# A change to a kernel

A Trainium2 kernel in raw Bass. Each change is traced through the code before it is run; then its result is given, and at the end why.

## The inputs

From the reference program:

~~~python
kernel_name = 'mk_xattn_seq_d1_seqx_r4_a8b0ba'
_drawn_inputs = setup_inputs
def setup_inputs(seed: int=0):
    np.random.seed(seed)
    _w = jnp.asarray
    def _rec_inputs():
        import jax
        import jax.numpy as jnp
        _rk = jax.random.key(seed)
        x = -0.0003929 + 0.9999 * jax.random.normal(jax.random.fold_in(_rk, 1), (1, 2048, 256), jnp.float32)
        _lenS = 2048 - jax.random.randint(jax.random.fold_in(_rk, 7), (1,), 0, max(1, 2048 // 4) + 1, jnp.int32)
        _lenS2 = 1601 - jax.random.randint(jax.random.fold_in(_rk, 8), (1,), 0, max(1, 1601 // 4) + 1, jnp.int32)
        _ctx_1024P = jax.random.normal(jax.random.fold_in(_rk, 11), (1, 16, 256), jnp.float32)
        _ctx_1024c = jax.random.dirichlet(jax.random.fold_in(_rk, 511), 0.3 * jnp.ones((16,), jnp.float32), (1, 1601))
        _ctx_1024t = jnp.einsum('bsk,bkd->bsd', _ctx_1024c, _ctx_1024P)
        _ctx_1024t = _ctx_1024t * jax.lax.rsqrt(jnp.mean(jnp.square(_ctx_1024t)) + 1e-12) * 0.953939
        ctx_1024 = 0.000227908 + 0.99994 * (_ctx_1024t + 0.3 * jax.random.normal(jax.random.fold_in(_rk, 611), (1, 1601, 256), jnp.float32))
        itok_BxS_0_255 = jax.random.randint(jax.random.fold_in(_rk, 12), (1, 2048), 0, 64, jnp.int32)
        return (x, ctx_1024, itok_BxS_0_255)
    x, ctx_1024, itok_BxS_0_255 = _rec_inputs()
    def _L0_xattn_setup():
        import jax, jax.numpy as jnp
        import numpy as np
        import math
        EPS_RMS = 1.1920929e-07
        EPS_DEN = 1e-06
        def rmsnorm(x, gamma):
            ms = jnp.mean(x * x, axis=-1, keepdims=True)
            return x * jax.lax.rsqrt(ms + EPS_RMS) * gamma
        key = jax.random.key(seed)
        ks = jax.random.split(key, 8)
        B, T, K, D = (4, 1024, 64, 256)
        x_tokens = jax.random.normal(ks[0], (B, T, D), dtype=jnp.float32)
        ctx = jax.random.normal(ks[1], (B, K, D), dtype=jnp.float32)
        idx = jnp.sort(jax.random.randint(ks[2], (B, T), 0, K), axis=-1)
        s = 1.0 / math.sqrt(D)
        Wq = jax.random.normal(ks[3], (D, D), dtype=jnp.float32) * s
        Wk = jax.random.normal(ks[4], (D, D), dtype=jnp.float32) * s
        Wv = jax.random.normal(ks[5], (D, D), dtype=jnp.float32) * s
        Wo = jax.random.normal(ks[6], (D, D), dtype=jnp.float32) * s
        return {'x_tokens': x_tokens, 'ctx': ctx, 'ctx_index_per_token': idx, 'gamma_q': jnp.ones((D,), jnp.float32), 'gamma_kv': jnp.ones((D,), jnp.float32), 'Wq': Wq, 'Wk': Wk, 'Wv': Wv, 'Wo': Wo}
    _L0_xattn_all = _L0_xattn_setup()
    _L0_xattn_in = {k: v for k, v in _L0_xattn_all.items() if k in ('gamma_q', 'gamma_kv', 'Wq', 'Wk', 'Wv', 'Wo')}
    del _L0_xattn_all
    return {'x': x, 'ctx_1024': ctx_1024, 'itok_BxS_0_255': itok_BxS_0_255, 'L0_xattn_gamma_q': _L0_xattn_in['gamma_q'], 'L0_xattn_gamma_kv': _L0_xattn_in['gamma_kv'], 'L0_xattn_Wq': _L0_xattn_in['Wq'], 'L0_xattn_Wk': _L0_xattn_in['Wk'], 'L0_xattn_Wv': _L0_xattn_in['Wv'], 'L0_xattn_Wo': _L0_xattn_in['Wo']}
def setup_inputs(seed=0):
    import zlib
    import numpy as np
    out = dict(_drawn_inputs(seed))
    spreads = {'L0_xattn_gamma_q': (1.0, 0.2), 'L0_xattn_gamma_kv': (1.0, 0.2)}
    factors = {}
    for name, (base, spread) in spreads.items():
        noise = np.random.default_rng([zlib.crc32(name.encode()), seed]).standard_normal(out[name].shape)
        drawn = base * np.exp(spread * noise) if base else spread * noise
        out[name] = jnp.asarray(drawn.astype(out[name].dtype))
    for name, factor in factors.items():
        out[name] = (out[name] * factor).astype(out[name].dtype)
    return out
~~~

## The kernel

This version passes the check below. Parts that the changes do not touch are left out, as marked.

~~~python
from contextlib import ExitStack
import numpy as np
import concourse.bass as bass
from concourse import mybir
F32 = mybir.dt.float32
F32R = mybir.dt.float32r
I32 = mybir.dt.int32
ALU = mybir.AluOpType
ACT = mybir.ActivationFunctionType
AX_X = mybir.AxisListType.X
P = 128
EPS_RMS = 1.1920929e-07
EPS_DEN = 1e-06
HEADS = 16
NEIGHBOURS = 3
KEYS = 1601
HALF = P // 2
BLOCKS = -(-(KEYS + 1) // HALF)
ALIAS = BLOCKS * HALF - 1
ROWS = BLOCKS * HALF + 2
def local_attention(nc, x, x_t, ctx, ctx_t, index_row, index_cols, gamma_q, gamma_kv, wq_t, wkv_t, wo_t, y):
    T, D = x.shape
    HD = D // HEADS
    C = D // P
    PAIR = 2 * P
    PAIRS = T // PAIR
    LAST = PAIRS - 1
    ND = NEIGHBOURS * D
    G = 2 * ND
    NH = 2 * NEIGHBOURS * HEADS
    BOUND = EPS_DEN * HD
    SQUARE_SCALE = (BOUND / D) ** 0.5
    with ExitStack() as stack:
        def sb(name, shape, dt=F32):
            return stack.enter_context(nc.sbuf_tensor(name, shape, dt))
        def sem(name):
            return stack.enter_context(nc.semaphore(name))
        wq = sb("wq", [P, C, D])
        wkv = sb("wkv", [P, C, 2 * D])
        wo = sb("wo", [P, C, D])
# ... lines 41 to 46 stand in the diff
        key_half = sb("key_half", [P, 1])
        key = sb("key", [P, 1])
        off_centre = sb("off_centre", [P, T // P])
        reach_part = sb("reach_part", [P, 1])
        reach_max = sb("reach_max", [1, 1])
        beyond = sb("beyond", [1, 1], I32)
        cx = sb("cx", [P, NEIGHBOURS, D])
# ... lines 54 to 68 stand in the diff
        bound = sb("bound", [P, T // P])
        onehot = sb("onehot", [P, T], F32R)
        q = sb("q", [P, 2, 2, D])
        prod = sb("prod", [P, G])
# ... lines 73 to 78 left out
        weight_n = sb("weight_n", [P, 2, NH])
        wv = sb("wv", [P, 2, G])
        part = sb("part", [P, 2, D])
# ... lines 82 to 92 stand in the diff
        ps_v = stack.enter_context(nc.psum_tensor("ps_v", [P, G], F32))
        ps_qy = stack.enter_context(nc.psum_tensor("ps_qy", [P, 2, D], F32))
        ps_t = stack.enter_context(nc.psum_tensor("ps_t", [P, C, PAIR], F32))
        in_index_part = sem("in_index_part")
        in_cx = sem("in_cx")
        in_cx_t = sem("in_cx_t")
        in_index = sem("in_index")
        in_index_rest = sem("in_index_rest")
        in_k = sem("in_k")
        in_v = sem("in_v")
        in_q = sem("in_q")
# ... lines 104 to 109 stand in the diff
        key_half_ready = sem("key_half_ready")
        key_ready = sem("key_ready")
        off_centre_ready = sem("off_centre_ready")
        part_max_ready = sem("part_max_ready")
        part_max_turned = sem("part_max_turned")
        max_ready = sem("max_ready")
        beyond_ready = sem("beyond_ready")
        wq_ready = sem("wq_ready")
# ... lines 118 to 132 stand in the diff
        bound_ready = sem("bound_ready")
        k_picked = sem("k_picked")
        v_picked = sem("v_picked")
# ... lines 136 to 143 left out
        v_weighed = sem("v_weighed")
# ... lines 145 to 147 left out
        turned_copied = sem("turned_copied")
        y_ready = sem("y_ready")
# ... lines 150 to 154 left out
        last_turned_copied = [sem("last_turned_copied_0"), sem("last_turned_copied_1")]
        last_y_ready = sem("last_y_ready")
        last_finished = sem("last_finished")
        far_in = sem("far_in")
# ... lines 159 to 190 stand in the diff
        x_t_tiles = x_t.rearrange("(c p) t -> p c t", p=P)
# ... lines 192 to 210 stand in the diff
            sp.dma_start(wq[:], wq_t.rearrange("(c p) n -> p c n", p=P)).then_inc(in_q, 16)
            def load(p):
                if p >= 2:
                    sp.wait_ge(in_x[p % 2], 32 * (p // 2))
                    sp.wait_ge(q_ready, p - 1)
                sp.dma_start(xt[:, p % 2], x_t_tiles[:, :, p * PAIR:(p + 1) * PAIR]).then_inc(in_x[p % 2], 16)
                sp.dma_start(xs[:, 2 * p:2 * p + 2], x_tiles[:, 2 * p:2 * p + 2]).then_inc(in_x[p % 2], 16)
            def store(p):
                sp.wait_ge(finished, p + 1)
                sp.dma_start(y_tiles[:, 2 * p:2 * p + 2], xs[:, 2 * p:2 * p + 2]).then_inc(stored, 16)
            load(0)
            sp.dma_start(wkv[:, :, D:2 * D], wkv_t_tiles[:, :, D:2 * D]).then_inc(in_v, 16)
            load(1)
            sp.dma_start(index_all[:, PAIR:T], index_row[:, PAIR:T].broadcast_to([P, T - PAIR])).then_inc(in_index_rest, 16)
            sp.dma_start(wo[:], wo_t.rearrange("(c p) n -> p c n", p=P)).then_inc(in_o, 16)
# ... lines 226 to 242 stand in the diff
                store(p)
            for a in range(2):
                sp.wait_ge(last_finished, a + 1)
                n = 2 * LAST + a
                sp.dma_start(y_tiles[:, n], xs[:, n]).then_inc(stored, 16)
            sp.wait_ge(stored, 16 * (PAIRS + 1))
        @block.scalar
# ... lines 250 to 282 stand in the diff
                    reach(act, bound_ready, n)
                    nc.scalar.activation(x_sq[:], xs[:, n], ACT.Square, scale=SQUARE_SCALE,
                                         accum_out=bound[:, n:n + 1]).then_inc(bound_ready, 1)
            def copy_q(p):
                act.wait_ge(q_ready, p + 1)
                reach(act, multiplied, p - 1)
                nc.scalar.activation(q[:, p % 2], ps_qy[:], ACT.Copy).then_inc(q_copied, 1)
            def copy_turned(p):
                act.wait_ge(turned, p + 1)
                reach(act, y_ready, p - 1)
                nc.scalar.activation(o_t[:, p % 2], ps_t[:], ACT.Copy).then_inc(turned_copied, 1)
            def copy_y(p):
                act.wait_ge(y_ready, p + 1)
                reach(act, finished, p - 1)
                nc.scalar.activation(y_sb[:, p % 2], ps_qy[:], ACT.Copy).then_inc(y_copied, 1)
            def weigh(p):
                act.wait_ge(scored, 2 * p + 2)
                reach(act, weighed, p)
                nc.scalar.activation(positive[:], score[:, p % 2], ACT.Relu).then_inc(clipped, 1)
# ... lines 302 to 311 stand in the diff
                if 1 <= p <= PAIRS:
                    weigh(p - 1)
                if p >= 4:
                    copy_y(p - 4)
                if 3 <= p <= LAST + 2:
                    copy_turned(p - 3)
                if p + 2 <= LAST:
# ... lines 319 to 359 stand in the diff
            nc.vector.tensor_reduce(reach_part[:], off_centre[:], AX_X, ALU.max,
                                    apply_absolute_value=True).then_inc(part_max_ready, 1)
            dve.wait_ge(key_int_ready, 1)
            nc.vector.tensor_scalar(key_half[:], key_int[:], float(HALF), -float(HALF), ALU.is_ge,
# ... lines 364 to 377 stand in the diff
                dve.wait_ge(in_index_rest, 16)
                dve.wait_ge(in_index, 16)
                nc.vector.memset(far_k[:], 0.0).then_inc(far_cleared, 1)
                nc.vector.memset(far_v[:], 0.0).then_inc(far_cleared, 1)
# ... lines 382 to 396 stand in the diff
                                                ALU.mult).then_inc(far_alias_ready, 1)
                        dve.wait_ge(far_alias_ready, (b - 1) * PAIRS + p + 1)
                        nc.vector.scalar_tensor_tensor(out=far_index[:], in0=pair_index, scalar=KEYS + 1.0,
                                                       in1=far_alias[:], op0=ALU.min, op1=ALU.add).then_inc(far_index_ready, 1)
                        dve.wait_ge(far_index_ready, (b - 1) * PAIRS + p + 1)
                        nc.vector.tensor_scalar(far_onehot[:], far_index[:], far_key[:, 0:1], None,
                                                ALU.is_equal).then_inc(far_onehot_ready, 1)
                        dve.wait_ge(far_picked, (b - 1) * PAIRS + p + 1)
                        for far, ps in ((far_k, ps_k), (far_v, ps_v)):
# ... lines 406 to 420 stand in the diff
                    if p <= LAST:
                        dve.wait_ge(k_picked, p + 1)
                        nc.vector.tensor_tensor(ps_k[:], ps_k[:], far_k[:, p], ALU.add).then_inc(far_k_joined, 1)
                        dve.wait_ge(far_k_joined, p + 1)
                    if p >= 2:
                        dve.wait_ge(v_picked, p - 1)
                        ps = values_bank(p - 2)
                        nc.vector.tensor_tensor(ps[:], ps[:], far_v[:, p - 2], ALU.add).then_inc(far_v_joined, 1)
                        dve.wait_ge(far_v_joined, p - 1)
            def multiply_keys(p):
                dve.wait_ge(k_picked, p + 1)
                dve.wait_ge(q_copied, p + 1)
                reach(dve, scored, 2 * p)
                nc.vector.tensor_tensor(prod[:].rearrange(by_pair, a=2, j=NEIGHBOURS),
                                        ps_k[:].rearrange(by_pair, a=2, j=NEIGHBOURS),
                                        q[:, p % 2].unsqueeze(2).to_broadcast([P, 2, NEIGHBOURS, D]),
                                        ALU.mult).then_inc(multiplied, 1)
            def sum_heads(p, a):
                dve.wait_ge(multiplied, p + 1)
                reach(dve, clipped, p - 1)
                nc.vector.tensor_reduce(score[:, p % 2, a * NH // 2:(a + 1) * NH // 2],
                                        prod[:, a * ND:(a + 1) * ND].rearrange("p (n d) -> p n d", d=HD), AX_X,
                                        ALU.add).then_inc(scored, 1)
            def sum_weights(p):
                dve.wait_ge(weighed, p + 1)
                nc.vector.tensor_reduce(total[:].rearrange("p (a h) -> p a h", a=2),
                                        weight[:].rearrange("p (a j h) -> p a h j", a=2, j=NEIGHBOURS), AX_X,
                                        ALU.add).then_inc(totalled, 1)
            def bound_total(p):
                dve.wait_ge(totalled, p + 1)
                dve.wait_ge(bound_ready, 2 * p + 2)
                nc.vector.scalar_tensor_tensor(out=total_b[:].rearrange("p (a h) -> p a h", a=2),
                                               in0=bound[:, 2 * p:2 * p + 2].unsqueeze(2).to_broadcast([P, 2, HEADS]),
                                               scalar=BOUND * EPS_RMS,
                                               in1=total[:].rearrange("p (a h) -> p a h", a=2), op0=ALU.add,
                                               op1=ALU.max).then_inc(bounded, 1)
            def invert_total(p):
                dve.wait_ge(bounded, p + 1)
                nc.vector.reciprocal(inverse[:], total_b[:]).then_inc(inverted, 1)
            def normalise(p):
                dve.wait_ge(inverted, p + 1)
                reach(dve, v_weighed, 2 * p - 2)
                nc.vector.tensor_tensor(weight_n[:, p % 2].rearrange("p (a j h) -> p a j h", a=2, j=NEIGHBOURS),
                                        weight[:].rearrange("p (a j h) -> p a j h", a=2, j=NEIGHBOURS),
                                        inverse[:].rearrange("p (a h) -> p a h", a=2).unsqueeze(2).to_broadcast([P, 2, NEIGHBOURS, HEADS]),
                                        ALU.mult).then_inc(normalised, 1)
            def weigh_values(p, a):
                dve.wait_ge(normalised, p + 1)
                dve.wait_ge(v_picked, p + 1)
                reach(dve, summed, p - 1)
                nc.vector.tensor_tensor(wv[:, p % 2, a * ND:(a + 1) * ND].rearrange("p (n d) -> p n d", d=HD),
                                        values_bank(p)[:, a * ND:(a + 1) * ND].rearrange("p (n d) -> p n d", d=HD),
                                        weight_n[:, p % 2, a * NH // 2:(a + 1) * NH // 2].unsqueeze(2).to_broadcast([P, NH // 2, HD]),
                                        ALU.mult).then_inc(v_weighed, 1)
            for p in range(PAIRS):
                join_far(p)
                multiply_keys(p)
                sum_heads(p, 0)
                if p >= 1:
# ... lines 480 to 488 stand in the diff
                    weigh_values(p - 2, 0)
                if p >= 1:
                    invert_total(p - 1)
                if p >= 2:
                    weigh_values(p - 2, 1)
# ... lines 494 to 503 stand in the diff
            weigh_values(LAST, 0)
            weigh_values(LAST, 1)
            w = wv[:, LAST % 2].rearrange(by_pair, a=2, j=NEIGHBOURS)
            dve.wait_ge(summed, LAST)
            dve.wait_ge(turned, LAST - 1)
            for a in range(2):
                dve.wait_ge(v_weighed, 2 * LAST + a + 1)
                nc.vector.tensor_tensor(part[:, a], w[:, a, 0], w[:, a, 1], ALU.add).then_inc(last_half_summed, 1)
# ... lines 512 to 524 stand in the diff
            nc.gpsimd.affine_select(out=ident[:], in_=ident[:], compare_op=ALU.not_equal, fill=1.0, base=0,
                                    pattern=[[-1, P]], channel_multiplier=1).then_inc(ident_ready, 1)
            def sum_neighbours(p):
                pool.wait_ge(v_weighed, 2 * p + 2)
                reach(pool, summed, p)
                w = wv[:, p % 2].rearrange(by_pair_pool, a=2, j=NEIGHBOURS)
                nc.gpsimd.tensor_tensor(part[:], w[:, :, 0], w[:, :, 1], ALU.add).then_inc(half_summed, 1)
                pool.wait_ge(half_summed, p + 1)
                reach(pool, turned, p - 1)
                nc.gpsimd.tensor_tensor(o[:, p % 2], part[:], w[:, :, 2], ALU.add).then_inc(summed, 1)
            def add_x(p):
                pool.wait_ge(y_copied, p + 1)
                nc.gpsimd.tensor_tensor(xs[:, 2 * p:2 * p + 2], xs[:, 2 * p:2 * p + 2], y_sb[:, p % 2],
                                        ALU.add).then_inc(finished, 1)
            by_pair_pool = "p (a j d) -> p a j d"
            for p in range(LAST + 2):
                if p < LAST:
                    sum_neighbours(p)
                if p >= 2:
# ... lines 544 to 566 stand in the diff
                pe.wait_ge(in_x[p % 2], 32 * (p // 2 + 1))
                if p == 0:
                    pe.wait_ge(wq_ready, C)
                reach(pe, q_copied, p)
                reach(pe, y_copied, p - 5)
                for a in range(2):
                    for c in range(C):
                        last = nc.tensor.matmul(ps_qy[:, a], xt[:, p % 2, c, a * P:(a + 1) * P], wq[:, c],
                                                start=c == 0, stop=c == C - 1)
                last.then_inc(q_ready, 1)
# ... lines 577 to 589 stand in the diff
                for a in range(2):
                    for c in range(C):
                        last = nc.tensor.transpose(ps_t[:, c, a * P:(a + 1) * P], o[:, p % 2, a, c * P:(c + 1) * P], ident[:])
                last.then_inc(turned, 1)
            def project_out(p):
                pe.wait_ge(turned_copied, p + 1)
                pe.wait_ge(q_copied, min(p + 6, PAIRS))
                reach(pe, y_copied, p)
                if p == 0:
                    pe.wait_ge(in_o, 16)
                for a in range(2):
                    for c in range(C):
# ... lines 602 to 635 stand in the diff
                if p + 1 <= LAST:
                    pick_keys(p + 1)
                if p >= 3:
# ... lines 639 to 659 stand in the diff
                    last = nc.tensor.matmul(last_y[a], o_t[:, LAST % 2, c, a * P:(a + 1) * P], wo[:, c],
                                            start=c == 0, stop=c == C - 1)
                last.then_inc(last_y_ready, 1)
def kernel(x, ctx_1024, itok_BxS_0_255, L0_xattn_gamma_q, L0_xattn_gamma_kv, L0_xattn_Wq, L0_xattn_Wk, L0_xattn_Wv,
# ... lines 664 to 668 left out
    zeros = np.zeros((ROWS - len(ctx) - 2, ctx.shape[1]), ctx.dtype)
    ctx = np.concatenate([zeros[:1], ctx, zeros, ctx[:1]])
    index = np.asarray(itok_BxS_0_255)
    arrays = {
# ... lines 673 to 677 left out
        "index_cols": index.reshape(P, -1),
# ... lines 679 to 692 left out
~~~

## The check

Each version is built for the chip and then run in the instruction-level simulator with its race detector on. The run must end, and the outputs must be finite and agree with the reference within bounds. A version can fail by a data race, a semaphore race, a deadlock, NaN or inf, wrong values, a read of memory that it has not written, or a refusal by the build. The simulator fills memory that was never written with NaN and refuses most reads of bytes that still belong to an earlier tile.

## Change 1, to the kernel above

~~~diff
--- before.py
+++ after.py
@@ -41,6 +41,8 @@
         gq = sb("gq", [P, C])
         gkv = sb("gkv", [P, C])
         ident = sb("ident", [P, P])
+        zeros = sb("zeros", [P, P])
+        zeros_root = sb("zeros_root", [P, 1])
         index_all = sb("index_all", [P, T], I32)
         index_part = sb("index_part", [P, T // P], I32)
         key_int = sb("key_int", [P, 1], I32)
@@ -54,15 +56,14 @@
         cx_sq = sb("cx_sq", [P, D])
         cx_t = sb("cx_t", [P, C, HALF + 2])
         cx_tg = sb("cx_tg", [P, C, NEIGHBOURS, 2, HALF])
+        table = sb("table", [P, 2, ND], F32R)
         sums = sb("sums", [P, NEIGHBOURS])
-        mean = sb("mean", [P, NEIGHBOURS])
+        mean_4th = sb("mean_4th", [P, NEIGHBOURS])
+        half_root = sb("half_root", [P, NEIGHBOURS])
+        half_root_inv = sb("half_root_inv", [P, NEIGHBOURS])
+        ratio = sb("ratio", [P, NEIGHBOURS])
         root = sb("root", [P, NEIGHBOURS])
-        root_inv = sb("root_inv", [P, NEIGHBOURS])
-        ratio = sb("ratio", [P, NEIGHBOURS])
-        root_2 = sb("root_2", [P, NEIGHBOURS])
         rescale = sb("rescale", [P, NEIGHBOURS])
-        scaled = sb("scaled", [P, 2, ND])
-        table = sb("table", [P, 2, ND], F32R)
         xs = sb("xs", [P, T // P, D])
         xt = sb("xt", [P, 2, C, PAIR])
         x_sq = sb("x_sq", [P, D])
@@ -82,11 +83,16 @@
         o = sb("o", [P, 2, 2, D])
         o_t = sb("o_t", [P, 2, C, PAIR])
         y_sb = sb("y_sb", [P, 2, 2, D])
+        far_cx = sb("far_cx", [P, NEIGHBOURS, D])
+        far_cx_t = sb("far_cx_t", [P, C, HALF + 2])
+        far_cx_tg = prod[:, 0:C * NEIGHBOURS * P].rearrange("p (c j a v) -> p c j a v", c=C, j=NEIGHBOURS, a=2)
+        far_table = sb("far_table", [P, 2, ND], F32R)
+        far_rescale = sb("far_rescale", [P, NEIGHBOURS])
         far_key = sb("far_key", [P, 1])
         far_onehot = sb("far_onehot", [P, PAIR], F32R)
         far_alias = sb("far_alias", [P, PAIR])
         far_index = sb("far_index", [P, PAIR])
-        far_start = sb("far_start", [P, 2])
+        far_start = sb("far_start", [P, 1])
         far_k = sb("far_k", [P, PAIRS, G])
         far_v = sb("far_v", [P, PAIRS, G])
         ps_k = stack.enter_context(nc.psum_tensor("ps_k", [P, G], F32))
@@ -104,6 +110,7 @@
         in_o = sem("in_o")
         in_x = [sem("in_x_even"), sem("in_x_odd")]
         stored = sem("stored")
+        zeros_ready = sem("zeros_ready")
         ident_zero = sem("ident_zero")
         ident_ready = sem("ident_ready")
         key_int_ready = sem("key_int_ready")
@@ -118,15 +125,15 @@
         cx_tg_ready = sem("cx_tg_ready")
         rows_squared = sem("rows_squared")
         mean_ready = sem("mean_ready")
+        half_root_ready = sem("half_root_ready")
+        half_root_inv_ready = sem("half_root_inv_ready")
+        ratio_ready = sem("ratio_ready")
         root_ready = sem("root_ready")
-        root_inv_ready = sem("root_inv_ready")
-        ratio_ready = sem("ratio_ready")
-        root_2_ready = sem("root_2_ready")
         rescale_ready = sem("rescale_ready")
-        projected = sem("projected")
-        scaled_ready = sem("scaled_ready")
-        rounded = sem("rounded")
-        table_ready = sem("table_ready")
+        k_table = dict(projected=sem("k_projected"), rounded=sem("k_rounded"), ready=sem("k_table_ready"))
+        v_table = dict(projected=sem("v_projected"), rounded=sem("v_rounded"), ready=sem("v_table_ready"))
+        far_v_table = dict(projected=sem("far_v_projected"), rounded=sem("far_v_rounded"),
+                           ready=sem("far_v_table_ready"))
         onehot_ready = sem("onehot_ready")
         q_ready = sem("q_ready")
         q_copied = sem("q_copied")
@@ -159,32 +166,12 @@
         far_cleared = sem("far_cleared")
         far_key_ready = sem("far_key_ready")
         far_alias_ready = sem("far_alias_ready")
-        far_clamped = sem("far_clamped")
         far_index_ready = sem("far_index_ready")
-        far_cx_tg_ready = sem("far_cx_tg_ready")
-        far_rows_squared = sem("far_rows_squared")
-        far_mean_ready = sem("far_mean_ready")
-        far_root_ready = sem("far_root_ready")
-        far_root_inv_ready = sem("far_root_inv_ready")
-        far_ratio_ready = sem("far_ratio_ready")
-        far_root_2_ready = sem("far_root_2_ready")
-        far_rescale_ready = sem("far_rescale_ready")
-        far_projected = sem("far_projected")
-        far_scaled = sem("far_scaled")
-        far_rounded = sem("far_rounded")
-        far_table_ready = sem("far_table_ready")
         far_onehot_ready = sem("far_onehot_ready")
         far_picked = sem("far_picked")
         far_added = sem("far_added")
         far_k_joined = sem("far_k_joined")
         far_v_joined = sem("far_v_joined")
-        near_steps = dict(tg=cx_tg_ready, squared=rows_squared, mean=mean_ready, root=root_ready,
-                          root_inv=root_inv_ready, ratio=ratio_ready, root_2=root_2_ready, rescale=rescale_ready,
-                          projected=projected, scaled=scaled_ready, rounded=rounded, table=table_ready)
-        far_steps = dict(tg=far_cx_tg_ready, squared=far_rows_squared, mean=far_mean_ready, root=far_root_ready,
-                         root_inv=far_root_inv_ready, ratio=far_ratio_ready, root_2=far_root_2_ready,
-                         rescale=far_rescale_ready, projected=far_projected, scaled=far_scaled, rounded=far_rounded,
-                         table=far_table_ready)
         block = stack.enter_context(nc.Block())
         x_tiles = x.rearrange("(n p) d -> p n d", p=P)
         y_tiles = y.rearrange("(n p) d -> p n d", p=P)
@@ -192,19 +179,18 @@
         ctx_t_tiles = ctx_t.rearrange("(c p) k -> p c k", p=P)
         wkv_t_tiles = wkv_t.rearrange("(c p) n -> p c n", p=P)
         ctx3 = bass.AP(tensor=ctx.tensor, offset=ctx.offset, ap=[[D, BLOCKS * HALF], [D, NEIGHBOURS], [1, D]])
-        TABLE_STEPS = 2 * NEIGHBOURS
         FAR_LOADS = 3 * 16
+        WARM_UPS = 8
         def reach(eng, semaphore, value):
             if not isinstance(value, int) or value > 0:
                 eng.wait_ge(semaphore, value)
         BANK = 512
-        last_t = ps_v[:, 0:D].rearrange("p (c t) -> p c t", c=C)
-        last_y = [ps_v[:, BANK:BANK + D], ps_v[:, 2 * BANK:2 * BANK + D]]
+        last_t = [ps_v[:, a * BANK:a * BANK + D].rearrange("p (c t) -> p c t", c=C) for a in range(2)]
+        last_y = [ps_v[:, 2 * BANK:2 * BANK + D], ps_k[:, 0:D]]
         def values_bank(p):
             return ps_k if p == LAST else ps_v
         @block.sync
         def _(sp):
-            sp.dma_start(index_part[:], index_cols).then_inc(in_index_part, 16)
             sp.dma_start(cx[0:HALF], ctx3[0:HALF]).then_inc(in_cx, 16)
             sp.dma_start(cx[HALF:P], ctx3[0:HALF]).then_inc(in_cx, 16)
             sp.dma_start(wkv[:, :, 0:D], wkv_t_tiles[:, :, 0:D]).then_inc(in_k, 16)
@@ -226,17 +212,12 @@
             sp.wait_ge(beyond_ready, 1)
             is_beyond = sp.value_load(beyond[0:1, 0:1], min_val=0, max_val=1)
             with sp.If(is_beyond > 0):
-                sp.wait_ge(in_cx, 32)
-                sp.wait_ge(in_cx_t, 32)
                 with sp.Fori(1, BLOCKS) as b:
-                    sp.wait_ge(far_table_ready, (b - 1) * TABLE_STEPS + 1)
-                    sp.dma_start(cx_t[:], ctx_t_tiles[:, :, bass.ds(b * HALF, HALF + 2)]).then_inc(far_in, 16)
-                    sp.dma_start(cx[0:HALF], ctx3[bass.ds(b * HALF, HALF)]).then_inc(far_in, 16)
-                    sp.dma_start(cx[HALF:P], ctx3[bass.ds(b * HALF, HALF)]).then_inc(far_in, 16)
-                sp.wait_ge(far_table_ready, (BLOCKS - 1) * TABLE_STEPS + 1)
-                sp.dma_start(cx_t[:], ctx_t_tiles[:, :, 0:HALF + 2]).then_inc(far_in, 16)
-                sp.dma_start(cx[0:HALF], ctx3[0:HALF]).then_inc(far_in, 16)
-                sp.dma_start(cx[HALF:P], ctx3[0:HALF]).then_inc(far_in, 16)
+                    sp.wait_ge(cx_tg_ready, b * C)
+                    sp.dma_start(far_cx_t[:], ctx_t_tiles[:, :, bass.ds(b * HALF, HALF + 2)]).then_inc(far_in, 16)
+                    sp.wait_ge(rows_squared, b * NEIGHBOURS)
+                    sp.dma_start(far_cx[0:HALF], ctx3[bass.ds(b * HALF, HALF)]).then_inc(far_in, 16)
+                    sp.dma_start(far_cx[HALF:P], ctx3[bass.ds(b * HALF, HALF)]).then_inc(far_in, 16)
             for p in range(2, PAIRS):
                 load(p)
             for p in range(LAST):
@@ -250,33 +231,37 @@
         def _(act):
             act.dma_start(cx_t[:], ctx_t_tiles[:, :, 0:HALF + 2]).then_inc(in_cx_t, 16)
             act.dma_start(gkv[:], gamma_kv).then_inc(in_cx_t, 16)
+            act.dma_start(index_part[:], index_cols).then_inc(in_index_part, 16)
             act.dma_start(gq[:], gamma_q).then_inc(in_q, 16)
             act.dma_start(index_all[:, 0:PAIR], index_row[:, 0:PAIR].broadcast_to([P, PAIR])).then_inc(in_index, 16)
-            def row_roots(arrived, count, steps, n):
-                act.wait_ge(arrived, count)
+            def row_roots(rows, n):
                 for j in range(NEIGHBOURS):
-                    reach(act, steps["squared"], n * NEIGHBOURS + j + (steps is far_steps))
-                    nc.scalar.activation(cx_sq[:], cx[:, j], ACT.Square,
-                                         accum_out=sums[:, j:j + 1]).then_inc(steps["squared"], 1)
-                act.wait_ge(steps["mean"], n + 1)
-                nc.scalar.activation(root[:], mean[:], ACT.Sqrt).then_inc(steps["root"], 1)
-            def round_table(kv, steps, n):
+                    reach(act, rows_squared, n * NEIGHBOURS + j)
+                    nc.scalar.activation(cx_sq[:], rows[:, j], ACT.Square,
+                                         accum_out=sums[:, j:j + 1]).then_inc(rows_squared, 1)
+                act.wait_ge(mean_ready, n + 1)
+                nc.scalar.activation(half_root[:], mean_4th[:], ACT.Sqrt).then_inc(half_root_ready, 1)
+            def round_table(to, kv, scale, steps, n):
+                ps = (ps_k, ps_v)[kv]
                 for j in range(NEIGHBOURS):
-                    act.wait_ge(steps["scaled"], n * TABLE_STEPS + kv * NEIGHBOURS + j + 1)
-                    nc.scalar.activation(table[:, kv, j * D:(j + 1) * D], scaled[:, kv, j * D:(j + 1) * D],
-                                         ACT.Copy).then_inc(steps["rounded"], 1)
+                    act.wait_ge(steps["projected"], n * 2 + j // 2 + 1)
+                    nc.scalar.activation(to[:, kv, j * D:(j + 1) * D], ps[:, j * D:(j + 1) * D], ACT.Copy,
+                                         scale=scale[:, j:j + 1]).then_inc(steps["rounded"], 1)
+            act.wait_ge(zeros_ready, 1)
+            nc.scalar.activation(zeros_root[:], zeros[:, 0:1], ACT.Sqrt)
+            act.wait_ge(in_cx, 32)
+            row_roots(cx, 0)
+            act.wait_ge(rescale_ready, 1)
+            round_table(table, 0, rescale, k_table, 0)
             act.wait_ge(beyond_ready, 1)
             is_beyond = act.value_load(beyond[0:1, 0:1], min_val=0, max_val=1)
             with act.If(is_beyond > 0):
-                act.wait_ge(in_cx_t, 32)
-                nc.scalar.activation(cx_sq[:, 0:1], gkv[:, 0:1], ACT.Square).then_inc(far_rows_squared, 1)
                 with act.Fori(1, BLOCKS) as b:
-                    row_roots(far_in, b * FAR_LOADS, far_steps, b - 1)
-                    round_table(0, far_steps, b - 1)
-                    round_table(1, far_steps, b - 1)
-                act.wait_ge(far_in, BLOCKS * FAR_LOADS)
-                act.wait_ge(far_rows_squared, 1 + (BLOCKS - 1) * NEIGHBOURS)
-            row_roots(in_cx, 32, near_steps, 0)
+                    act.wait_ge(far_in, b * FAR_LOADS)
+                    row_roots(far_cx, b)
+                    act.wait_ge(rescale_ready, b + 1)
+                    round_table(far_table, 0, far_rescale, k_table, b)
+                    round_table(far_table, 1, far_rescale, far_v_table, b - 1)
             def squares(p):
                 act.wait_ge(in_x[p % 2], 32 * (p // 2 + 1))
                 for n in (2 * p, 2 * p + 1):
@@ -302,10 +287,9 @@
                 act.wait_ge(clipped, p + 1)
                 reach(act, normalised, p)
                 nc.scalar.activation(weight[:], positive[:], ACT.Square).then_inc(weighed, 1)
-            round_table(0, near_steps, 0)
             copy_q(0)
             squares(0)
-            round_table(1, near_steps, 0)
+            round_table(table, 1, rescale, v_table, 0)
             copy_q(1)
             squares(1)
             for p in range(PAIRS + 3):
@@ -319,41 +303,36 @@
                     copy_q(p + 2)
                     squares(p + 2)
             act.wait_ge(last_turned, 1)
-            nc.scalar.activation(o_t[:, LAST % 2, :, 0:P], ps_t[:, :, 0:P], ACT.Copy).then_inc(last_turned_copied[0], 1)
+            nc.scalar.activation(o_t[:, LAST % 2, :, 0:P], last_t[0], ACT.Copy).then_inc(last_turned_copied[0], 1)
         @block.vector
         def _(dve):
-            def scale_context(arrived, count, steps):
-                dve.wait_ge(arrived, count)
+            def scale_context(to, columns):
                 for c in range(C):
-                    first = cx_t[:, c, 0:HALF]
+                    first = columns[:, c, 0:HALF]
                     around = bass.AP(tensor=first.tensor, offset=first.offset,
                                      ap=[first.ap[0], [1, NEIGHBOURS], [0, 2], [1, HALF]])
-                    nc.vector.tensor_scalar(cx_tg[:, c], around, gkv[:, c:c + 1], None,
-                                            ALU.mult).then_inc(steps["tg"], 1)
-            def invert_norm(steps, n):
-                dve.wait_ge(steps["squared"], (n + 1) * NEIGHBOURS + (steps is far_steps))
-                nc.vector.tensor_scalar(mean[:], sums[:], 1.0 / D, EPS_RMS, ALU.mult, ALU.add).then_inc(steps["mean"], 1)
-                dve.wait_ge(steps["root"], n + 1)
-                nc.vector.reciprocal(root_inv[:], root[:]).then_inc(steps["root_inv"], 1)
-                dve.wait_ge(steps["root_inv"], n + 1)
-                nc.vector.tensor_tensor(ratio[:], mean[:], root_inv[:], ALU.mult).then_inc(steps["ratio"], 1)
-                dve.wait_ge(steps["ratio"], n + 1)
-                nc.vector.tensor_tensor(root_2[:], root[:], ratio[:], ALU.add).then_inc(steps["root_2"], 1)
-                dve.wait_ge(steps["root_2"], n + 1)
-                nc.vector.reciprocal(rescale[:], root_2[:]).then_inc(steps["rescale"], 1)
-                dve.wait_ge(steps["rescale"], n + 1)
-            def fill_table(kv, steps, n):
+                    nc.vector.tensor_scalar(to[:, c], around, gkv[:, c:c + 1], None,
+                                            ALU.mult).then_inc(cx_tg_ready, 1)
+            def take_mean(n):
+                dve.wait_ge(rows_squared, (n + 1) * NEIGHBOURS)
+                nc.vector.tensor_scalar(mean_4th[:], sums[:], 0.25 / D, 0.25 * EPS_RMS, ALU.mult, ALU.add).then_inc(mean_ready, 1)
+            def invert_norm(to, n):
+                dve.wait_ge(half_root_ready, n + 1)
+                nc.vector.reciprocal(half_root_inv[:], half_root[:]).then_inc(half_root_inv_ready, 1)
+                dve.wait_ge(half_root_inv_ready, n + 1)
+                nc.vector.tensor_tensor(ratio[:], mean_4th[:], half_root_inv[:], ALU.mult).then_inc(ratio_ready, 1)
+                dve.wait_ge(ratio_ready, n + 1)
+                nc.vector.tensor_tensor(root[:], half_root[:], ratio[:], ALU.add).then_inc(root_ready, 1)
+                dve.wait_ge(root_ready, n + 1)
+                nc.vector.reciprocal(to[:], root[:]).then_inc(rescale_ready, 1)
+            def fill_table(to, kv, scale, steps, n):
                 ps = (ps_k, ps_v)[kv]
-                first = n * TABLE_STEPS + kv * NEIGHBOURS
-                for j in range(NEIGHBOURS):
-                    dve.wait_ge(steps["projected"], n * 4 + kv * 2 + j // 2 + 1)
-                    nc.vector.tensor_scalar(scaled[:, kv, j * D:(j + 1) * D], ps[:, j * D:(j + 1) * D],
-                                            rescale[:, j:j + 1], 2.0, ALU.mult, ALU.mult).then_inc(steps["scaled"], 1)
                 for j in range(NEIGHBOURS):
                     at = slice(j * D, (j + 1) * D)
-                    dve.wait_ge(steps["rounded"], first + j + 1)
-                    nc.vector.tensor_tensor(table[HALF:P, kv, at], scaled[HALF:P, kv, at],
-                                            table[HALF:P, kv, at].bitcast(F32), ALU.subtract).then_inc(steps["table"], 1)
+                    dve.wait_ge(steps["rounded"], n * NEIGHBOURS + j + 1)
+                    nc.vector.scalar_tensor_tensor(out=to[HALF:P, kv, at], in0=ps[HALF:P, at],
+                                                   scalar=scale[HALF:P, j:j + 1], in1=to[HALF:P, kv, at].bitcast(F32),
+                                                   op0=ALU.mult, op1=ALU.subtract).then_inc(steps["ready"], 1)
             dve.wait_ge(in_index_part, 16)
             nc.vector.tensor_scalar(off_centre[:], index_part[:], -(HALF - 1) / 2, None, ALU.add).then_inc(off_centre_ready, 1)
             dve.wait_ge(off_centre_ready, 1)
@@ -364,14 +343,25 @@
                                     ALU.mult).then_inc(key_half_ready, 1)
             dve.wait_ge(key_half_ready, 1)
             nc.vector.tensor_tensor(key[:], key_int[:], key_half[:], ALU.add).then_inc(key_ready, 1)
-            dve.wait_ge(part_max_turned, 1)
-            nc.vector.tensor_reduce(reach_max[:], ps_t[0:1, 0, 0:P], AX_X, ALU.max).then_inc(max_ready, 1)
-            dve.wait_ge(max_ready, 1)
-            nc.vector.tensor_scalar(beyond[:], reach_max[:], float(HALF // 2), None, ALU.is_gt).then_inc(beyond_ready, 1)
-            dve.wait_ge(key_ready, 1)
             def find(first, end):
                 nc.vector.tensor_scalar(onehot[:, first:end], index_all[:, first:end], key[:, 0:1], None,
                                         ALU.is_equal).then_inc(onehot_ready, 1)
+            dve.wait_ge(in_cx_t, 32)
+            scale_context(cx_tg, cx_t)
+            dve.wait_ge(part_max_turned, 1)
+            nc.vector.tensor_reduce(reach_max[:], ps_t[0:1, 0, 0:P], AX_X, ALU.max).then_inc(max_ready, 1)
+            take_mean(0)
+            dve.wait_ge(max_ready, 1)
+            nc.vector.tensor_scalar(beyond[:], reach_max[:], float(HALF // 2), None, ALU.is_gt).then_inc(beyond_ready, 1)
+            invert_norm(rescale, 0)
+            dve.wait_ge(key_ready, 1)
+            dve.wait_ge(in_index, 16)
+            find(0, PAIR)
+            dve.wait_ge(in_q, 32)
+            for c in range(C):
+                nc.vector.tensor_scalar(wq[:, c], wq[:, c], gq[:, c:c + 1], None, ALU.mult).then_inc(wq_ready, 1)
+            dve.wait_ge(rescale_ready, 1)
+            fill_table(table, 0, rescale, k_table, 0)
             dve.wait_ge(beyond_ready, 1)
             is_beyond = dve.value_load(beyond[0:1, 0:1], min_val=0, max_val=1)
             with dve.If(is_beyond > 0):
@@ -382,15 +372,18 @@
                 nc.vector.tensor_copy(far_key[:], key[:]).then_inc(far_key_ready, 1)
                 dve.wait_ge(far_cleared, 2)
                 dve.wait_ge(far_key_ready, 1)
-                nc.vector.memset(far_start[:, 0:1], 0.0).then_inc(far_added, 1)
-                nc.vector.memset(far_start[:, 1:2], 0.0).then_inc(far_table_ready, 1)
+                dve.wait_ge(k_table["ready"], NEIGHBOURS)
+                nc.vector.memset(far_start[:], 0.0).then_inc(far_added, 1)
                 with dve.Fori(1, BLOCKS) as b:
-                    scale_context(far_in, b * FAR_LOADS, far_steps)
+                    dve.wait_ge(far_in, b * FAR_LOADS)
+                    scale_context(far_cx_tg, far_cx_t)
                     nc.vector.tensor_scalar(far_key[:], far_key[:], float(HALF), None, ALU.add).then_inc(far_key_ready, 1)
                     dve.wait_ge(far_key_ready, b + 1)
-                    invert_norm(far_steps, b - 1)
-                    fill_table(0, far_steps, b - 1)
-                    fill_table(1, far_steps, b - 1)
+                    take_mean(b)
+                    invert_norm(far_rescale, b)
+                    dve.wait_ge(rescale_ready, b + 1)
+                    fill_table(far_table, 0, far_rescale, k_table, b)
+                    fill_table(far_table, 1, far_rescale, far_v_table, b - 1)
                     with dve.Fori(0, PAIRS) as p:
                         pair_index = index_all[:, bass.ds(p * PAIR, PAIR)]
                         nc.vector.tensor_scalar(far_alias[:], pair_index, -1.0, ALIAS + 1.0, ALU.is_equal,
@@ -406,15 +399,6 @@
                             at = far[:, bass.ds(p, 1)].rearrange("p a g -> p (a g)")
                             nc.vector.tensor_tensor(at, at, ps[:], ALU.add).then_inc(far_added, 1)
                 dve.wait_ge(far_added, 1 + 2 * PAIRS * (BLOCKS - 1))
-                dve.wait_ge(far_in, BLOCKS * FAR_LOADS)
-            scale_context(in_cx_t, 32, near_steps)
-            dve.wait_ge(in_q, 32)
-            for c in range(C):
-                nc.vector.tensor_scalar(wq[:, c], wq[:, c], gq[:, c:c + 1], None, ALU.mult).then_inc(wq_ready, 1)
-            dve.wait_ge(in_index, 16)
-            find(0, PAIR)
-            invert_norm(near_steps, 0)
-            fill_table(0, near_steps, 0)
             by_pair = "p (a j d) -> p a j d"
             def join_far(p):
                 with dve.If(is_beyond > 0):
@@ -480,9 +464,9 @@
                     sum_weights(p - 1)
                 sum_heads(p, 1)
                 if p == 0:
-                    fill_table(1, near_steps, 0)
                     dve.wait_ge(in_index_rest, 16)
                     find(PAIR, T)
+                    fill_table(table, 1, rescale, v_table, 0)
                 if p >= 1:
                     bound_total(p - 1)
                 if p >= 2:
@@ -494,10 +478,10 @@
                 if p >= 1:
                     normalise(p - 1)
             join_far(LAST + 1)
+            sum_weights(LAST)
             weigh_values(LAST - 1, 0)
-            sum_weights(LAST)
+            bound_total(LAST)
             weigh_values(LAST - 1, 1)
-            bound_total(LAST)
             invert_total(LAST)
             normalise(LAST)
             join_far(LAST + 2)
@@ -512,13 +496,15 @@
                 dve.wait_ge(last_half_summed, a + 1)
                 nc.vector.tensor_tensor(o[:, LAST % 2, a], part[:, a], w[:, a, 2], ALU.add).then_inc(last_summed, 1)
             dve.wait_ge(last_turned, 2)
-            nc.vector.tensor_copy(o_t[:, LAST % 2, :, P:PAIR], last_t[:]).then_inc(last_turned_copied[1], 1)
+            dve.wait_ge(y_ready, LAST - 1)
+            nc.vector.tensor_copy(o_t[:, LAST % 2, :, P:PAIR], last_t[1]).then_inc(last_turned_copied[1], 1)
             for a in range(2):
                 dve.wait_ge(last_y_ready, a + 1)
                 n = 2 * LAST + a
                 nc.vector.tensor_tensor(xs[:, n], xs[:, n], last_y[a], ALU.add).then_inc(last_finished, 1)
         @block.gpsimd
         def _(pool):
+            nc.gpsimd.memset(zeros[:], 0.0).then_inc(zeros_ready, 1)
             nc.gpsimd.memset(ident[:], 0.0).then_inc(ident_zero, 1)
             nc.gpsimd.iota(key_int[:], [[0, 1]], base=0, channel_multiplier=1).then_inc(key_int_ready, 1)
             pool.wait_ge(ident_zero, 1)
@@ -544,23 +530,22 @@
                     add_x(p - 2)
         @block.tensor
         def _(pe):
-            def project_context(kv, steps, n):
+            def project_context(columns, kv, steps):
                 ps = (ps_k, ps_v)[kv]
-                pe.wait_ge(steps["tg"], (n + 1) * C)
                 for j in range(NEIGHBOURS):
                     for c in range(C):
-                        rows = cx_tg[:, c, j].rearrange("p a v -> p (a v)")
+                        rows = columns[:, c, j].rearrange("p a v -> p (a v)")
                         last = nc.tensor.matmul(ps[:, j * D:(j + 1) * D], rows, wkv[:, c, kv * D:(kv + 1) * D],
                                                 start=c == 0, stop=c == C - 1)
                     if j > 0:
                         last.then_inc(steps["projected"], 1)
-            def pick(ps, onehots, kv):
+            def pick(ps, onehots, rows, kv):
                 for a in range(2):
                     at = a * ND
                     while at < (a + 1) * ND:
                         end = min((a + 1) * ND, (at // BANK + 1) * BANK)
                         last = nc.tensor.matmul(ps[:, at:end], onehots[:, a * P:(a + 1) * P],
-                                                table[:, kv, at - a * ND:end - a * ND], start=True, stop=True)
+                                                rows[:, kv, at - a * ND:end - a * ND], start=True, stop=True)
                         at = end
                 return last
             def project_q(p):
@@ -577,13 +562,13 @@
             def pick_keys(p):
                 pe.wait_ge(onehot_ready, 1 if p == 0 else 2)
                 reach(pe, multiplied, p)
-                pick(ps_k, onehot[:, p * PAIR:(p + 1) * PAIR], 0).then_inc(k_picked, 1)
+                pick(ps_k, onehot[:, p * PAIR:(p + 1) * PAIR], table, 0).then_inc(k_picked, 1)
             def pick_values(p):
                 if p == LAST:
                     pe.wait_ge(multiplied, PAIRS)
                 else:
                     reach(pe, v_weighed, 2 * p)
-                pick(values_bank(p), onehot[:, p * PAIR:(p + 1) * PAIR], 1).then_inc(v_picked, 1)
+                pick(values_bank(p), onehot[:, p * PAIR:(p + 1) * PAIR], table, 1).then_inc(v_picked, 1)
             def turn(p):
                 pe.wait_ge(summed, p + 1)
                 reach(pe, turned_copied, p)
@@ -602,34 +587,37 @@
                         last = nc.tensor.matmul(ps_qy[:, a], o_t[:, p % 2, c, a * P:(a + 1) * P], wo[:, c],
                                                 start=c == 0, stop=c == C - 1)
                 last.then_inc(y_ready, 1)
+            pe.wait_ge(zeros_ready, 1)
+            for _ in range(WARM_UPS):
+                nc.tensor.matmul(ps_v[:, 0:P], zeros[:], zeros[:], start=True, stop=True)
             pe.wait_ge(part_max_ready, 1)
             pe.wait_ge(ident_ready, 1)
             nc.tensor.transpose(ps_t[0:1, 0, 0:P], reach_part[:], ident[:]).then_inc(part_max_turned, 1)
+            pe.wait_ge(in_k, 16)
+            pe.wait_ge(cx_tg_ready, C)
+            project_context(cx_tg, 0, k_table)
+            project_q(0)
             pe.wait_ge(beyond_ready, 1)
             is_beyond = pe.value_load(beyond[0:1, 0:1], min_val=0, max_val=1)
-            pe.wait_ge(in_k, 16)
             with pe.If(is_beyond > 0):
                 pe.wait_ge(in_v, 16)
                 with pe.Fori(1, BLOCKS) as b:
                     pe.wait_ge(far_added, (b - 1) * (2 * PAIRS) + 1)
-                    project_context(0, far_steps, b - 1)
-                    project_context(1, far_steps, b - 1)
+                    pe.wait_ge(cx_tg_ready, (b + 1) * C)
+                    project_context(far_cx_tg, 0, k_table)
+                    project_context(far_cx_tg, 1, far_v_table)
                     with pe.Fori(0, PAIRS) as p:
-                        pe.wait_ge(far_table_ready, b * TABLE_STEPS + 1)
+                        pe.wait_ge(far_v_table["ready"], b * NEIGHBOURS)
                         pe.wait_ge(far_onehot_ready, (b - 1) * PAIRS + p + 1)
                         pe.wait_ge(far_added, ((b - 1) * PAIRS + p) * 2 + 1)
-                        pick(ps_k, far_onehot, 0)
-                        pick(ps_v, far_onehot, 1).then_inc(far_picked, 1)
+                        pick(ps_k, far_onehot, far_table, 0)
+                        pick(ps_v, far_onehot, far_table, 1).then_inc(far_picked, 1)
                 pe.wait_ge(far_added, 1 + 2 * PAIRS * (BLOCKS - 1))
-            project_context(0, near_steps, 0)
-            project_q(0)
-            pe.wait_ge(table_ready, NEIGHBOURS)
+            pe.wait_ge(k_table["ready"], NEIGHBOURS)
             pick_keys(0)
             pe.wait_ge(in_v, 16)
-            project_context(1, near_steps, 0)
+            project_context(cx_tg, 1, v_table)
             project_q(1)
-            pe.wait_ge(table_ready, TABLE_STEPS)
-            pick_values(0)
             for p in range(PAIRS):
                 if p >= 4:
                     project_out(p - 4)
@@ -639,21 +627,22 @@
                     turn(p - 3)
                 if p + 2 <= LAST:
                     project_q(p + 2)
-                if p >= 2:
+                if p == 1:
+                    pe.wait_ge(v_table["ready"], NEIGHBOURS)
+                if p >= 1:
                     pick_values(p - 1)
             pick_values(LAST)
             for p in (LAST - 3, LAST - 2):
                 project_out(p)
                 turn(p + 1)
-            project_out(LAST - 1)
-            pe.wait_ge(turned_copied, LAST)
             pe.wait_ge(v_weighed, 2 * LAST)
             for a in range(2):
                 pe.wait_ge(last_summed, a + 1)
                 for c in range(C):
-                    to = ps_t[:, c, 0:P] if a == 0 else last_t[:, c]
-                    last = nc.tensor.transpose(to, o[:, LAST % 2, a, c * P:(c + 1) * P], ident[:])
+                    last = nc.tensor.transpose(last_t[a][:, c], o[:, LAST % 2, a, c * P:(c + 1) * P], ident[:])
                 last.then_inc(last_turned, 1)
+            project_out(LAST - 1)
+            pe.wait_ge(v_weighed, 2 * PAIRS)
             for a in range(2):
                 pe.wait_ge(last_turned_copied[a], 1)
                 for c in range(C):
~~~

### Trace

1. Hunks in order.
- SBUF: adds `zeros`, `zeros_root`, `mean_4th`, `half_root*`, `far_cx`, `far_cx_t`, `far_table`, `far_rescale`; drops `scaled`; `far_cx_tg` aliases `prod`.
- Semaphores: `zeros_ready`, `k_table`, `v_table`, `far_v_table`; the far steps now share the near semaphores.
- `last_t[a]` moves to `ps_v` banks 0 and 1; `last_y` becomes `ps_v` bank 2 and `ps_k[:, 0:D]`.
- SP: the `index_part` load moves to ACT; far loads use their own tiles.
- ACT: a warm-up Sqrt; `round_table` reads PSUM with a scale; near keys come before the `If`.
- DVE: `fill_table` reads PSUM; prologue reordered; `find(PAIR, T)` moved; a new `y_ready` wait.
- Pool: memset of `zeros`.
- PE: warm-ups into `ps_v`, `pick_values(0)` moved into the loop, tail reordered.

2. Constants: D=256, C=2, T=2048, PAIRS=8, LAST=7, ND=768, G=1536 (three banks). `ps_k` j=0 and j=1 lie in bank 0 (columns 0:256, 256:512), j=2 in bank 1. The far sum needs T//P=16 indices per partition against |index−31.5|>32. Indices lie in 0..63, so the maximum is 31.5, `beyond`=0 and every `If` body is skipped.

3. Warm-up Sqrt: `nc.scalar.activation(zeros_root[:], zeros[:, 0:1], ACT.Sqrt)` follows `act.wait_ge(zeros_ready, 1)`, so it reads written zeros. No later line touches `zeros_root`, so no access pairs with that write. The PE warm-ups wait on `zeros_ready` and write `ps_v[:, 0:P]`; the next writer there is PE, and the Trainium skill page "PSUM — Partial Sum Buffer" states that matmuls complete in program order.

4. Near key table, PE side. `project_context` increments `k_projected` after j=1 (value 1) and after j=2 (value 2). ACT waits `n*2 + j//2 + 1`: 1, 1, 2. While ACT reads bank 0, PE writes only bank 1 for j=2. The PE–ACT pair is kept apart by bank.

5. Near key table, ACT against DVE. Do both engines touch `ps_k` bank 0 at once?
- ACT issues j=0 (reads `ps[:, 0:256]`, increments `k_rounded` to 1) and then j=1 (reads `ps[:, 256:512]`, all 128 partitions), needing only `k_projected` ≥ 1, already met.
- DVE j=0 waits `steps["rounded"] >= n*NEIGHBOURS + j + 1` = 1 and then reads `in0=ps[HALF:P, 0:256]`: bank 0, quadrants 2 and 3.
- ACT j=1 carries no wait on `k_table_ready`, and DVE j=0 does not wait for `k_rounded` ≥ 2.
- The ACT read of bank 0 columns 256:512 and the DVE read of bank 0 columns 0:256 are therefore unordered, on shared quadrants 2 and 3.
- The page "PSUM — Partial Sum Buffer" states that two engines on one bank × quadrant collide, ScalarE read against VectorE read included, even on disjoint columns.
- In the passing version only DVE read these banks: ACT copied from `scaled` in SBUF. The change puts a second engine on the bank.

This is a PSUM bank conflict with no ordering line. DVE j=0 becomes ready on the completion of ACT j=0, provided DVE has already reached `fill_table`, and ACT j=1 follows ACT j=0 with its wait already met. DVE's preceding waits (`in_index`, `in_q`, `rescale_ready`) do not depend on ACT j=1.

6. Rest of that table. DVE j=1 waits `k_rounded` ≥ 2 and reads bank 0 while ACT j=2 reads bank 1, so those two are apart. DVE j=2 waits 3. The value table repeats the pattern on `ps_v` bank 0: ACT j=1 against DVE j=0 through `v_rounded` ≥ 1, a second instance of the same gap.

7. Values. `mean_4th` = m/4 and `half_root` = √m/2. `ratio` = (m/4)/(√m/2) = √m/2, so `root` = √m and `rescale` = 1/√m, matching the old `2.0/root_2`. The residual `(ps*scale) − rounded` matches the old `scaled − table`. Operands: one PSUM tensor input; the SBUF scalar and `in1` both start at partition 64; the ACT scale is a `[P,1]` SBUF pointer read after `rescale_ready` ≥ 1. Whether the builder accepts a scaled Copy into float32r is not shown by the printed lines.

8. Prologue waits. DVE `take_mean(0)` needs `rows_squared` ≥ 3, which ACT gives after `in_cx` 32. ACT then waits `mean_ready` 1, and DVE `invert_norm` waits `half_root_ready` 1. `part_max_turned` needs `part_max_ready` from DVE earlier in its stream. PE waits `cx_tg_ready` ≥ 2, given before DVE waits on `part_max_turned`. `project_q(0)` needs `wq_ready` 2, which DVE gives before `fill_table`, and `k_projected` is incremented before that wait. SP issues `wq`, `in_x` and `in_v` loads before its `beyond_ready` wait. No cycle forms.

9. Value pick moved. `pick_keys(0)` waits `k_table_ready` ≥ 3, after all ACT and DVE reads of `ps_k`. In loop p=0, `pick_keys(1)` needs `onehot_ready` 2, given by `find(PAIR, T)` at DVE p=0, now ahead of `fill_table`. `pick_values(0)` at p=1 waits `v_table_ready` ≥ 3 before overwriting `ps_v`. DVE needs `v_picked` 1 at p=2, after `multiply_keys(2)`; `pick_keys(2)` at PE p=1 needs only `multiplied` 2, so the chain advances.

10. Tail.
- `last_t[0]` and `last_t[1]` overwrite `ps_v` after `v_weighed` ≥ 14, which covers pair 6's reads. ACT reads bank 0 behind `copy_y(6)`, after PE has written bank 1.
- `last_y[1]` is `ps_k` bank 0, written after `v_weighed` ≥ 16, which covers pair 7's reads.
- `o_t[:, 1]` was last read by `project_out(5)`. The DVE copy waits `y_ready` ≥ 6. ACT's copy waits `last_turned` ≥ 1, a later PE completion than `project_out(5)`, and the preceding `copy_y(6)` waits `y_ready` 7.
- Possible cycle: ACT `copy_y(6)` (p=10) needs `project_out(6)`, now behind the last transposes. Those need `last_summed`, which DVE gives after `summed` ≥ 7 and `turned` ≥ 6. Pool gives `summed` 7 at its p=6, after `add_x(3)` (`y_copied` 4). `project_out(6)` needs `turned_copied` 7 (ACT p=9) and `y_copied` 6 (ACT p=9, from `project_out(5)`). All are reachable, so the tail ends.

11. Space. The new tiles add 0.5+3+0.5+6 KiB and lose 6 KiB, about 4 KiB more per partition. The total cannot be formed because lines 73 to 78 are left out.

12. Weighing. No deadlock, unwritten read or wrong value follows from the executed path. The unordered ACT and DVE reads of `ps_k` bank 0 in step 5 are present in the program on every schedule, come early, and recur on `ps_v`. The pair is read against read on disjoint columns, so a report depends on the detector counting reads by bank, which the Trainium skill treats as a collision. The forecast is a PSUM bank conflict in the near key table; a pass is the alternative if such reads go unflagged.

Verdict before the run: it fails with a data race (chance of passing: 42 in 100).

### Result

The version failed with a data race.

~~~text
PsumBankConflict: PSUM bank conflict (core 0): DVE READ(ps_k) and the earlier Activation READ(ps_k) both use PSUM bank 0, partitions 64-95, and nothing orders them: the earlier instruction is Activation instruction #12 and engine DVE is only synchronized with Activation instructions through #11.
Prior Instruction I-165 : ACT Activation wait:S[k_projected]>=1 out=[dt.float32r@table_set+256:[[1536, 128], [1, 256]]] in=[dt.float32@ps_k_set+256:[[1536, 128], [1, 256]], 0, dt.float32@rescale_set+1:[[3, 128], [1, 1]], 0] func=ActivationFunctionType.Copy  update:S[k_rounded]++1
Current Instruction I-423 : DVE TensorScalarPtr wait:S[k_rounded]>=1 out=[dt.float32r@table_set+98304:[[1536, 64], [1, 256]]] in=[dt.float32@ps_k_set+98304:[[1536, 64], [1, 256]], dt.float32@rescale_set+192:[[3, 64], [1, 1]], dt.float32@table_set+98304:[[1536, 64], [1, 256]]] op0=AluOpType.mult reverse0=False op1=AluOpType.subtract reverse1=False apply_transpose=False is_tensor_scalar_addr=False is_scalar_tensor_tensor=True is_tensor_tensor_scan=False negate_second_output=False  update:S[k_table_ready]++1
~~~

## Trying a fix

Step 5 found this fault: Activation I-165 is `round_table` j=1, reading `ps_k` from column 256; DVE I-423 is `fill_table` j=0, released at `k_rounded` 1. DVE must wait for 2 there; the shared helper mends `ps_v` and the far tables too.

~~~diff
--- before.py
+++ after.py
@@ -330,5 +330,5 @@
                 for j in range(NEIGHBOURS):
                     at = slice(j * D, (j + 1) * D)
-                    dve.wait_ge(steps["rounded"], n * NEIGHBOURS + j + 1)
+                    dve.wait_ge(steps["rounded"], n * NEIGHBOURS + max(j + 1, 2))
                     nc.vector.scalar_tensor_tensor(out=to[HALF:P, kv, at], in0=ps[HALF:P, at],
                                                    scalar=scale[HALF:P, j:j + 1], in1=to[HALF:P, kv, at].bitcast(F32),
~~~

The DVE waits become 2, 2 and 3. Both bank 0 reads on ACT then precede the first DVE read, and ACT j=2 uses bank 1 until count 3. ACT reaches count 2 without any `ready` increment, so the wait adds no cycle, and no space is added. The remaining risk is a fault later in the reordered tail or the left-out space total; the traced tail waits look sufficient. Chance of passing: 85 in 100.

The patched version passed the check.

The patched version passed, so the bank conflict is gone from both near tables and no second fault shows on this input; it was not run on a chip. The patch cures the fault. It gives up only the overlap of the DVE j=0 read with the ACT j=1 read, which is the conflict itself. The far tables use the same helper, but their `If` bodies were skipped, so the run does not test them.

## Why change 1 failed

The rule comes from the Trainium skill page "PSUM — Partial Sum Buffer": two engines on one bank × quadrant collide, read against read and disjoint columns included. The old kernel had the same `first + j + 1` wait, but there ACT read `scaled` in SBUF and only DVE read these banks.

By that page a chip would be harmed when the reads overlap: `PSUM_COLLISION` is raised and the readers mostly get wrong data (not run).

The trace in hindsight. The forecast was right, by the right cause, and step 5 decided it. Step 1 is loose where it says that the far steps share the near semaphores, since the far value table has its own in `far_v_table`. The result settles step 12's doubt, since the detector does flag unordered reads by bank. It also settles step 7's: the build accepted the scaled Copy into float32r. Step 6's second instance on `ps_v` was not reported; the patched version lacks it, because the same wait changes there. Steps 8 and 10 found no deadlock, and the patched version, which leaves those waits as they were, ended in the simulator. The `If` bodies dismissed in step 2 were not run.

To carry over. When a change makes a second engine read or write a PSUM tensor, map each slice to its 2 KiB bank. Check that waits order, one way or the other, every two accesses that different engines make to one bank and quadrant, reads included, and not only the accesses to the same columns.
